# A change to a kernel

A Trainium2 kernel in Tile. Each change is traced through the code before it is run; then its result is given, and at the end why.

## The inputs

The reference program's inputs, by name, type and shape:

~~~text
x: float32 [4, 512, 256]
ctx_2048: float32 [4, 1024, 512]
mask_S_fk1: float32 [512]
mask_S_fk0: float32 [512]
L0_xattn_Wq: float32 [256, 1024]
L0_xattn_Wk: float32 [512, 1024]
L0_xattn_Wv: float32 [512, 1024]
L0_xattn_Wo: float32 [1024, 256]
L0_xattn_bo: float32 [256]
L0_xattn_token_indices_A: int32 [2]
L0_xattn_token_indices_B: int32 [2]
L1_xattn_wq: float32 [256, 256]
L1_xattn_wk: float32 [512, 64]
L1_xattn_wv: float32 [512, 64]
L1_xattn_wo: float32 [256, 256]
L1_xattn_norm_w: float32 [256]
L2_xattn_Wq: float32 [256, 1024]
L2_xattn_Wk: float32 [512, 1024]
L2_xattn_Wv: float32 [512, 1024]
L2_xattn_Wo: float32 [1024, 256]
L2_xattn_bo: float32 [256]
L2_xattn_token_indices_A: int32 [2]
L2_xattn_token_indices_B: int32 [2]
L3_xattn_Wq: float32 [256, 1024]
L3_xattn_Wk: float32 [512, 1024]
L3_xattn_Wv: float32 [512, 1024]
L3_xattn_Wo: float32 [1024, 256]
L3_xattn_bo: float32 [256]
L3_xattn_token_indices_A: int32 [2]
L3_xattn_token_indices_B: int32 [2]
~~~

## The kernel

This version passes the check below. Parts that the changes do not touch are left out, as marked.

~~~python
from contextlib import ExitStack
import concourse.bass as bass
import concourse.tile as tile
from concourse import mybir
from concourse.masks import make_identity
from concourse._compat import with_exitstack
FP = mybir.dt.float32
BF = mybir.dt.bfloat16
I32 = mybir.dt.int32
AF = mybir.ActivationFunctionType
ALU = mybir.AluOpType
AX = mybir.AxisListType
PSUM = bass.MemoryType.PSUM
P = 128
B, S, C = 4, 512, 256
T, CT = 1024, 512
NI = S // P
NT = T // P
KC = C // P
KT = CT // P
EPS = 1e-5
SUPPRESS = 20.0
class Group:
    def __init__(self, **kw):
        self.__dict__.update(kw)
        self.masked = self.l != 1
        self.w = {}
        self.rows = [slice(64 * j, 64 * (j + 1)) for j in range(2)]
        self.name = f"{self.l}_{self.b}_{self.u}"
def units(b):
    out = []
    for l in range(4):
        for u in range(8):
            out.append(
                Group(l=l, b=b, u=u, p=u, r=u // 2 ^ 1, h=u % 2, first=u == 0, last=u == 7)
            )
    return out
MASKED_TURNS = (
# ... lines 39 to 41 left out
GROUPED_TURNS = (
# ... lines 43 to 45 left out
CONTEXT_STEPS = ((1, 2, 3, 4), (5, 5, 6, 6), (7, 7, 8, 8))
def order():
    batches = [units(b) for b in range(B)]
    steps = []
    for turns in zip(MASKED_TURNS, GROUPED_TURNS):
        steps.append([None if s == "." else batches[int(s)].pop(0) for s in turns])
        assert all(g is None or g.masked == (n == 0) for n, g in enumerate(steps[-1]))
    assert not any(batches)
    return steps
@with_exitstack
def kernel_body(ctx: ExitStack, tc: tile.TileContext, a: dict, out: bass.AP):
    nc = tc.nc
    def pool(name, **kw):
        return ctx.enter_context(tc.tile_pool(name=name, bufs=1, **kw))
# ... lines 60 to 62 left out
    def t_(shape, tag, name, bufs=1, dtype=FP):
        return sb.tile(shape, dtype, tag=tag, name=name, bufs=bufs)
    ps_all = ps.tile([P, 8, S], FP, tag="ps", name="ps")
    given_back = dict.fromkeys(range(8), 0)
    returns = [0]
    tabled = [False]
    class Place:
        def __init__(self, width=2, last=2, among=(4, 5, 6, 7)):
            free = given_back
            if width == 2:
# ... lines 73 to 75 left out
                at = min(whole, key=lambda n: max(free[n], free[n + 1]))
            elif tabled[0] and any(n in free for n in among):
                at = min((n for n in among if n in free), key=lambda n: free[n])
            else:
                at = min(free, key=lambda n: free[n] + (2 if n ^ 1 in free else 0))
            self.banks = range(at, at + width)
            for n in self.banks:
                del free[n]
            self.ap = ps_all[:, at : at + width, :].rearrange("p n q -> p (n q)")
        def back(self, late=0):
            returns[0] += 1
            for n in self.banks:
                given_back[n] = returns[0] + late
    st_all = t_([P, 3, NT + 1, 2 * S], "st", "st")
    sets_free = [0, 1, 2]
    def st_slot(n):
        return st_all[:, n // (NT + 1), n % (NT + 1), :]
    def take_set(g):
        g.set = sets_free.pop(sets_free.index(min(sets_free)))
        g.st = [st_slot((NT + 1) * g.set + t) for t in range(NT)]
        g.mx = st_slot((NT + 1) * g.set + NT)
    def give_set(g):
        sets_free.append(g.set)
    ctx.enter_context(tc.manual_schedule())
    ident = t_([P, P], "ident", "ident")
    make_identity(nc, ident)
    ones = t_([P, P], "ones", "ones")
    nc.vector.memset(ones, 1.0)
    eps = t_([P, 1], "eps", "eps")
    nc.vector.memset(eps, EPS)
    def one_row(j):
        t = ident[:, j : j + 1]
        return t
    part = t_([P, 5], "part", "part")
    for n in range(3):
        nc.vector.tensor_tensor(part[:, n : n + 1], one_row(n), one_row(3 + n), ALU.add)
        nc.vector.tensor_tensor(part[:, n : n + 1], part[:, n : n + 1], one_row(64 + n), ALU.add)
        nc.vector.tensor_tensor(part[:, n : n + 1], part[:, n : n + 1], one_row(67 + n), ALU.add)
    for n in range(2):
        nc.vector.reduce_sum(part[:, 3 + n : 4 + n], ident[:, 3 * n : 3 * n + 3], axis=AX.X)
        rest = t_([P, 1], "rest", f"rest{n}")
        nc.vector.reduce_sum(rest, ident[:, 64 + 3 * n : 64 + 3 * n + 3], axis=AX.X)
        nc.vector.tensor_tensor(part[:, 3 + n : 4 + n], part[:, 3 + n : 4 + n], rest, ALU.add)
    aug_q = t_([P, S], "aug_q", "aug_q", dtype=BF)
    aug_k = {}
    MASKED = (0, 2, 3)
    NX = 4 * len(MASKED)
    FAR = 4.0 * T
    rank = t_([P, NX], "rank", "rank")
    key_rows = {}
    def order_keys():
        tok_i = t_([1, NX], "tok_i", "tok_i", dtype=I32)
        tok_f = t_([P, NX], "tok_f", "tok_f")
        for i, l in enumerate(MASKED):
            for j, n in enumerate("AB"):
                at = 4 * i + 2 * j
                (nc.sync, nc.scalar)[j].dma_start(
                    out=tok_i[:, at : at + 2],
                    in_=a[f"L{l}_xattn_token_indices_{n}"].rearrange("(o n) -> o n", o=1),
                )
        nc.vector.memset(tok_f, 0.0)
        nc.vector.tensor_copy(tok_f[0:1, :], tok_i)
        tok_place = Place(1)
        tok_all = tok_place.ap[:, 0:NX]
        nc.tensor.matmul(tok_all, lhsT=ones, rhs=tok_f, start=True, stop=True)
        def room(n, k=NX):
            return st_slot(17)[:, n * 256 : n * 256 + k]
        def square(n):
            return room(n, NX * NX).rearrange("p (j i) -> p j i", i=NX)
        def of_j(t):
            return t.rearrange("p (j o) -> p j o", o=1).to_broadcast([P, NX, NX])
        def of_i(t):
            return t.rearrange("p (o i) -> p o i", o=1).to_broadcast([P, NX, NX])
        tok, valid, first, far = (st_slot(17)[:, 768 + NX * n : 768 + NX * (n + 1)] for n in range(4))
        pos, key = t_([P, NT], "pos", "pos"), t_([P, NT], "key", "key")
        col, some = t_([P, 1], "col", "col"), t_([P, 4], "some", "some")
        before = square(0)
        nc.gpsimd.iota(
            before, pattern=[[1, NX], [-1, NX]], base=0, channel_multiplier=0,
            allow_small_or_imprecise_dtypes=True,
        )
        nc.gpsimd.iota(
            pos, pattern=[[P, NT]], base=0, channel_multiplier=1, allow_small_or_imprecise_dtypes=True
        )
        nc.vector.tensor_copy(tok, tok_all)
        tok_place.back()
        nc.vector.tensor_scalar(far, tok, 0.0, float(T), ALU.is_lt, ALU.mult)
        nc.vector.tensor_tensor(tok, tok, far, ALU.add)
        nc.vector.tensor_scalar(valid, tok, 0.0, None, ALU.is_ge)
        nc.vector.scalar_tensor_tensor(valid, tok, float(T), valid, ALU.is_lt, ALU.mult)
        same = square(1)
        nc.vector.tensor_tensor(same, of_j(tok), of_i(tok), ALU.is_equal)
        nc.vector.scalar_tensor_tensor(same, before, 0.5, same, ALU.is_gt, ALU.mult)
        nc.vector.tensor_reduce(first, same, AX.X, ALU.max)
        nc.vector.scalar_tensor_tensor(first, first, 0.5, valid, ALU.is_lt, ALU.mult)
        nc.vector.tensor_tensor(same, of_j(tok), of_i(tok), ALU.is_gt)
        nc.vector.tensor_tensor(same, same, of_i(first), ALU.mult)
        nc.vector.reduce_sum(rank, same, axis=AX.X)
        nc.vector.reduce_sum(some[:, 0:1], first, axis=AX.X)
        nc.vector.tensor_tensor(far, tok, rank, ALU.subtract)
        nc.vector.scalar_tensor_tensor(far, far, -FAR, first, ALU.add, ALU.mult)
        nc.vector.tensor_scalar(far, far, FAR, None, ALU.add)
# ... lines 178 to 199 left out
    def load_masks():
        def st_tile(name, shape, _n=[8]):
            _n[0] += 1
            return st_slot(_n[0])[:, 0 : shape[1]]
        m = st_tile("mask", (P, S))
        nc.vector.memset(m, 0.0)
        for j in range(2):
            for n, name in enumerate(("mask_S_fk1", "mask_S_fk0")):
                nc.sync.dma_start(
                    out=m[64 * j + 3 * n : 64 * j + 3 * n + 3, :], in_=a[name].partition_broadcast(3)
                )
        nc.vector.tensor_scalar(m, m, 1.0, SUPPRESS, ALU.subtract, ALU.mult)
        total = st_tile("mask_total", (P, S))
        nc.vector.memset(total, 0.0)
        for n in range(3):
            low = st_tile(f"mask_bf{n}", (P, S)).bitcast(BF)[:, 0:S]
            nc.vector.tensor_copy(low, m)
            wide = st_tile(f"mask_wide{n}", (P, S))
            nc.vector.tensor_copy(wide, low)
            nc.vector.scalar_tensor_tensor(
                total, wide, part[:, n : n + 1], total, ALU.mult, ALU.add
            )
            if n < 2:
                nc.vector.tensor_tensor(m, m, wide, ALU.subtract)
        nc.vector.tensor_copy(aug_q, total)
    def make_keys():
        key = st_slot(15)[:, 0:P]
        nc.gpsimd.iota(
            key, pattern=[[1, P]], base=0, channel_multiplier=0, allow_small_or_imprecise_dtypes=True
        )
        for i, l in enumerate(MASKED):
            at = []
            for j in range(2):
                t = st_slot(15 + i // 2)[:, (1 + 2 * (i % 2) + j) * P : (2 + 2 * (i % 2) + j) * P]
                one, two = (rank[:, 4 * i + 2 * j + n : 4 * i + 2 * j + n + 1] for n in range(2))
                nc.vector.tensor_scalar(t, key, one, None, ALU.is_equal)
                nc.vector.scalar_tensor_tensor(t, key, two, t, ALU.is_equal, ALU.max)
                at.append(t)
            nc.vector.scalar_tensor_tensor(at[0], at[1], 0.5, at[0], ALU.is_lt, ALU.mult)
            nc.vector.tensor_scalar(at[0], at[0], part[:, 3:4], None, ALU.mult)
            aug_k[l] = t_([P, P], f"aug_k{l}", f"aug_k{l}", dtype=BF)
            nc.vector.scalar_tensor_tensor(
                aug_k[l], at[1], part[:, 4:5], at[0], ALU.mult, ALU.add
            )
    columns = {}
    def load_column(name):
        t = t_([P, KC], "col" + name, "col" + name)
        nc.sync.dma_start(out=t, in_=a[name].rearrange("(k p) -> p k", p=P))
        columns[name] = t
    xs = {}
    ctx_kept = {
        b: dr.tile([P, KT, T], FP, tag=f"kept{b}", name=f"kept{b}", bufs=1) for b in range(B)
    }
    ctx_half, ctx_whole = {}, {}
    def new_half(b, n):
        ctx_half[b, n] = t_([P, KT, S], f"ctx{n}", f"ctx{n}_{b}")
    def fetch_half(b, n):
        new_half(b, n)
        nc.sync.dma_start(out=ctx_half[b, n], in_=ctx_kept[b][:, :, n * S : (n + 1) * S])
    def fetch_whole(b):
        at = sets_free.pop(sets_free.index(max(sets_free)))
        ctx_whole[b] = at, st_all[:, at, 0:KT, :]
        nc.sync.dma_start(out=ctx_whole[b][1], in_=ctx_kept[b])
    def drop_whole(b):
        sets_free.append(ctx_whole.pop(b)[0])
    x_all = t_([P, 4, KC, S], "x", "x")
    x_free, x_at = [0, 1, 2, 3], {}
    def new_state(l, b):
        x_at[l, b] = x_free.pop(0)
        xs[l, b] = x_all[:, x_at[l, b]]
        return xs[l, b]
    def drop_state(l, b):
        x_free.append(x_at[l, b])
    def load_parts(b, first):
        at_slot = [-1]
        def raw_tile(name, shape):
            if not first:
                return t_(list(shape), "stage", name)
            at_slot[0] += 1
            return st_slot(at_slot[0]).rearrange("p (i c) -> p i c", i=shape[1])
        def part_x():
            raw = raw_tile(f"xraw{b}", (P, NI, C))
            nc.sync.dma_start(out=raw, in_=a["x"][b].rearrange("(i p) c -> p i c", p=P))
            def rest():
                x = new_state(0, b)
                w = Place()
                m = w.ap
                for kc in range(KC):
                    for i in range(NI):
                        nc.tensor.transpose(
                            m[:, kc * S + i * P : kc * S + (i + 1) * P],
                            raw[:, i, kc * P : (kc + 1) * P], ident,
                        )
                return lambda: (nc.scalar.copy(x, m.rearrange("p (k q) -> p k q", q=S)), w.back())
            return rest
        def part_ctx(n):
# ... lines 296 to 301 left out
            for i in range(2):
                nc.gpsimd.indirect_dma_start(
                    out=raw[:, i, :], out_offset=None,
                    in_=a["ctx_2048"].rearrange("b t c -> (b t) c"),
                    in_offset=bass.IndirectOffsetOnAxis(
                        ap=key_rows[b][:, 2 * n + i : 2 * n + i + 1], axis=0
                    ),
                )
            def rest():
                w = Place()
                m = w.ap
                for k in range(KT):
                    for i in range(2):
                        nc.tensor.transpose(
                            m[:, (2 * k + i) * P : (2 * k + i + 1) * P],
                            raw[:, i, k * P : (k + 1) * P], ident,
                        )
                def evacuate():
                    if first:
                        if n % 2 == 0:
                            new_half(b, n // 2)
                        here = ctx_half[b, n // 2][:, :, n % 2 * 2 * P : (n % 2 + 1) * 2 * P]
                    else:
                        here = st_slot(19 + 2 * (n % 2)).rearrange("p (k q) -> p k q", k=KT)
                    nc.scalar.copy(here, m.rearrange("p (k q) -> p k q", q=2 * P))
                    w.back()
                    nc.sync.dma_start(
                        out=ctx_kept[b][:, :, 2 * n * P : 2 * (n + 1) * P], in_=here
                    )
# ... lines 331 to 333 left out
        return [part_x] + context if first else context + [part_x]
    def w_tile(g, n, kk, bufs):
        return t_([P, kk, P], f"w{n}", f"w{n}_{g.name}", bufs=bufs)
    def load_pair(n, q, halves=(slice(0, 2),), queue=nc.sync):
        g = masked[2 * q]
        w = t_([P, KT, 2 * P], f"w{n}", f"w{n}_{g.name}")
        for j, each in enumerate(masked[2 * q : 2 * q + 2]):
            each.w[n] = w[:, :, j * P : (j + 1) * P]
            each.w[n + "2"] = w
        def part(of):
            at = slice(of.start * P, of.stop * P)
            queue.dma_start(
                out=w[:, :, at],
                in_=a[f"L{g.l}_xattn_W{n}"][:, (g.p + of.start) * P : (g.p + of.stop) * P].rearrange(
                    "(k p) c -> p k c", p=P
                ),
            )
        return [lambda of=of: part(of) for of in halves]
    def load_grouped(g, n):
        if n == "k":
            w = t_([P, NT, P], "v1", f"wk_{g.name}")[:, 0 : KT // 2, :]
        else:
            room = t_([P, S], "o1", f"wv_{g.name}")
            w = room[:, 0 : S // 2]
            g.wqs = [t_([P, KC, P], "wq1", f"wq1_{g.name}")]
            g.wqs.append(room[:, S // 2 : S].rearrange("p (k c) -> p k c", c=P))
        w = w.rearrange("p k c -> p (k c)") if n == "k" else w
        g.w[n] = w.rearrange("p (k c) -> p k c", c=64)
        if n == "v":
            for i in range(2):
                for k in range(KC):
                    nc.sync.dma_start(
                        out=g.wqs[i][:, k, :].rearrange("p (g r) -> p g r", r=32),
                        in_=a["L1_xattn_wq"][k * P : (k + 1) * P, :].rearrange(
                            "p (g r) -> p g r", r=64
                        )[:, :, 32 * i : 32 * (i + 1)],
                    )
        nc.sync.dma_start(
            out=g.w[n], in_=a[f"L1_xattn_w{n}"].rearrange("(k p) c -> p k c", p=P)
        )
    def load_q(g):
        if g.masked:
            g.wq = w_tile(g, "q", KC, 2)
            nc.sync.dma_start(
                out=g.wq,
                in_=a[f"L{g.l}_xattn_Wq"][:, g.p * P : (g.p + 1) * P].rearrange("(k p) c -> p k c", p=P),
            )
    def load_o(g):
        if g.masked or g.u % 4 == 3:
            g.wo = t_([P, C], "wo", f"wo_{g.name}", bufs=4)
        if g.masked:
            nc.sync.dma_start(out=g.wo, in_=a[f"L{g.l}_xattn_Wo"][g.p * P : (g.p + 1) * P, :])
        elif g.u % 4 == 3:
            for i in range(4):
                at = 64 * i + 16 * g.r
                nc.sync.dma_start(out=g.wo[32 * i : 32 * (i + 1), :], in_=a["L1_xattn_wo"][at : at + 32, :])
    kts, qts = ([t_([P, S], f"{n}{h}", f"{n}{h}") for h in range(2)] for n in ("kt1", "qt1"))
    q_kept = [
        [dr.tile([S // 8, S], FP, tag=f"q{r}{h}", name=f"q{r}{h}", bufs=1) for h in range(2)]
        for r in range(4)
    ]
    o_kept = dr.tile([P, S], FP, tag="o_kept", name="o_kept", bufs=1)
    def clear_grouped():
        for h in range(2):
            nc.gpsimd.memset(kts[h], 0.0)
            nc.gpsimd.memset(qts[h], 0.0)
        for r in range(4):
            for h in range(2):
                nc.sync.dma_start(out=q_kept[r][h], in_=qts[h][0:64, :])
    def spare(b, n):
        at = (NT + 1) * ctx_whole[b][0] + KT + n // 2
        return st_slot(at)[:, n % 2 * S : (n % 2 + 1) * S]
    def fetch_queries(g):
        for h in range(2):
            for odd in range(2):
                nc.sync.dma_start(out=qts[h][64 * odd : 64 * (odd + 1), :], in_=q_kept[g.r][h])
    gq = {}
    def k_half(g, n):
        k_part(g, n, 0)
        return k_part(g, n, 1)
    def k_part(g, n, part):
        if not g.masked:
            return k_grouped(g, part)
        if n == 0 and part == 0:
            g.kt = t_([P, T], "kt", f"kt_{g.name}", bufs=2)
        if part == 0:
            g.k_place = Place(1)
        w = g.k_place
        m = w.ap
        for k in (2 * part, 2 * part + 1):
            nc.tensor.matmul(
                m, lhsT=g.w["k"][:, k, :], rhs=ctx_half[g.b, n][:, k, :],
                start=(k == 0), stop=(k == KT - 1),
            )
        if part:
            return lambda: (nc.scalar.copy(g.kt[:, n * 512 : (n + 1) * 512], m), w.back())
    def k_grouped(g, part):
        if part == 0:
            g.k_place = Place(1)
        w = g.k_place
        m = w.ap
        for k in (2 * part, 2 * part + 1):
            for odd in range(2):
                nc.tensor.matmul(
                    m[64 * odd : 64 * (odd + 1), :], lhsT=g.w["k"][:, k, :],
                    rhs=ctx_whole[g.b][1][:, k, :].rearrange("p (i e q) -> p e i q", e=2, q=P)[:, odd],
                    start=(k == 0), stop=(k == KT - 1),
                )
        def evacuate():
            here = spare(g.b, 0)
            nc.scalar.copy(here, m)
            w.back()
            for h in range(2):
                for odd in range(2):
                    for j in range(2):
                        there = 64 * odd + 32 * j
                        at = 64 * odd + 16 * (2 * h + j)
                        nc.sync.dma_start(out=kts[h][there : there + 16, :], in_=here[at : at + 16, :])
        if part:
            return evacuate
    def v_pair(g, n, half):
        if n == 0 and half == 0:
            pair_v = t_([P, NT, 2 * P], "v", f"v_{g.name}")
            for j in range(2):
                masked[g.n + j].v = pair_v[:, :, j * P : (j + 1) * P]
            g.v2 = pair_v
        if half == 0:
            g.v_place = Place(1)
        w = g.v_place
        m = w.ap
        t = 2 * n + half
        for k in range(KT):
            nc.tensor.matmul(
                m[:, half * 2 * P : (half + 1) * 2 * P],
                lhsT=ctx_half[g.b, t // 4][:, k, t % 4 * P : (t % 4 + 1) * P], rhs=g.w["v2"][:, k, :],
                start=(k == 0), stop=(k == KT - 1),
            )
        if half:
            return lambda: (
                nc.scalar.copy(
                    g.v2[:, 2 * n : 2 * n + 2, :], m.rearrange("p (t q) -> p t q", q=2 * P)
                ),
                w.back(),
            )
    early = [True]
    def small(n, shape):
        if early[0] and n == 5:
            return t_([P, KC, S], "xn", f"first{len(turns)}_{len(early)}")
        at = (22 if early[0] else 18) + n
        return st_slot(at).rearrange("p (i c) -> p i c", c=shape)
    def parts_of_context(b):
        a11, a12 = (ctx_half[b, 0][:, 2 * j : 2 * j + 2, :] for j in range(2))
        a21, a22 = (ctx_half[b, 1][:, 2 * j : 2 * j + 2, :] for j in range(2))
        return a11, a12, a21, a22, *(small(n, S) for n in range(4))
    def combine_context(b):
        a11, a12, a21, a22, s1, s2, s3, s4 = parts_of_context(b)
        for out_, x, y, op in (
            (s1, a21, a22, ALU.add), (s2, s1, a11, ALU.subtract),
            (s3, a11, a21, ALU.subtract), (s4, a12, s2, ALU.subtract),
        ):
            nc.gpsimd.tensor_tensor(out_, x, y, op)
    def parts_of_weights(w):
        b11, b12 = (w[:, 0:2, j * P : (j + 1) * P] for j in range(2))
        b21, b22 = (w[:, 2:4, j * P : (j + 1) * P] for j in range(2))
        t = small(4, P)
        return b11, b12, b21, b22, *(t[:, 2 * n : 2 * n + 2, :] for n in range(4))
    def combine_weights(w):
        b11, b12, b21, b22, t1, t2, t3, t4 = parts_of_weights(w)
        for out_, x, y in ((t1, b12, b11), (t2, b22, t1), (t3, b22, b12), (t4, b21, t2)):
            nc.gpsimd.tensor_tensor(out_, x, y, ALU.subtract)
    def seven_products(b, w, is_keys, out_of):
        a11, a12, _, a22, s1, s2, s3, s4 = parts_of_context(b)
        b11, _, b21, b22, t1, t2, t3, t4 = parts_of_weights(w)
        both = small(5, S)
        first, fifth = both[:, 0, :], both[:, 1, :]
        at = {}
        def product(place, left_, right, opens=False, ends=False):
            if opens:
                at[place] = Place(1)
            m = at[place].ap
            n = 0
            for t in range(1 if is_keys else NI):
                q = slice(t * P, (t + 1) * P)
                for k in range(2):
                    nc.tensor.matmul(
                        m if is_keys else m[:, q],
                        lhsT=right[:, k, :] if is_keys else left_[:, k, q],
                        rhs=left_[:, k, :] if is_keys else right[:, k, :],
                        start=opens and n == 0, stop=ends and k == 1 and t == (0 if is_keys else NI - 1),
                        skip_group_check=True,
                    )
                    n += 1
            return m
        def like(t):
            return t if is_keys else t.rearrange("p (t q) -> p t q", q=P)
        def one():
            m = product("a", a11, b11, True)
            return lambda: nc.scalar.copy(first, m)
        def five():
            m = product("e", s1, t1, True)
            return lambda: nc.scalar.copy(fifth, m)
        def six():
            m = product("a", s2, t2)
            return lambda: nc.scalar.copy(at["e"].ap, m)
        def two():
            m = product("f", a12, b21, True, True)
            return lambda: (
                nc.vector.tensor_tensor(out_of(0, 0), like(m), like(first), ALU.add),
                at["f"].back(),
            )
        def seven():
            m = product("a", s3, t3)
            return lambda: nc.scalar.copy(out_of(1, 1), like(m))
        def add_fifth(i):
            nc.gpsimd.tensor_tensor(out_of(i, 1), out_of(i, 1), like(fifth), ALU.add)
        def three():
            m = product("e", s4, b22, ends=True)
            return lambda: (nc.scalar.copy(out_of(0, 1), like(m)), at["e"].back(), add_fifth(0))
        def four():
            m = product("a", a22, t4, ends=True)
            return lambda: (nc.scalar.copy(out_of(1, 0), like(m)), at["a"].back(), add_fifth(1))
        return [(1.75, each) for each in (one, five, six, two, seven, three, four)]
    def fast_keys(one, two):
        def out_of(half, unit):
            if not hasattr(one, "kt"):
                for g in (one, two):
                    g.kt = t_([P, T], "kt", f"kt_{g.name}", bufs=2)
            return (one, two)[unit].kt[:, half * S : (half + 1) * S]
        return seven_products(one.b, one.w["k2"], True, out_of)
    def fast_values(g):
        def out_of(half, unit):
            if not hasattr(g, "v2"):
                pair_v = t_([P, NT, 2 * P], "v", f"v_{g.name}")
                for j in range(2):
                    masked[g.n + j].v = pair_v[:, :, j * P : (j + 1) * P]
                g.v2 = pair_v
            return g.v2[:, NI * half : NI * (half + 1), unit * P : (unit + 1) * P]
        return seven_products(g.b, g.w["v2"], False, out_of)
    def clear_values(g):
        g.v = t_([P, NT, P], "v1", f"v_{g.name}")
        nc.gpsimd.memset(g.v, 0.0)
    def v_quarter(g, n):
        if n == 0:
            g.v_place = Place(1)
        w = g.v_place
        m = w.ap
        for t in range(2 * n, 2 * n + 2):
            for k in range(KT):
                nc.tensor.matmul(
                    m[:, t * 64 : (t + 1) * 64],
                    lhsT=ctx_whole[g.b][1][:, k, t * P : (t + 1) * P], rhs=g.w["v"][:, k, :],
                    start=(k == 0), stop=(k == KT - 1),
                )
        def evacuate():
            v = g.v.rearrange("p t (g d) -> p t g d", d=32)
            nc.scalar.copy(v[:, :, :, 0:16], m.rearrange("p (t g d) -> p t g d", g=4, d=16))
            w.back()
            nc.scalar.copy(
                v[:, :, :, 16:17], ones[:, 0:32].rearrange("p (t g o) -> p t g o", t=8, o=1)
            )
        if n == 3:
            return evacuate
    def project_q(g):
        g.qt = t_([P, S], "qt", f"qt_{g.name}", bufs=2)
        x = xs[g.l, g.b]
        w = Place(1)
        m = w.ap
        for k in range(KC):
            nc.tensor.matmul(m, lhsT=g.wq[:, k, :], rhs=x[:, k, :], start=(k == 0), stop=(k == KC - 1))
        if g.last:
            drop_state(g.l, g.b)
        def evacuate():
            nc.scalar.mul(g.qt, m, 0.125)
            w.back()
        return evacuate
    def grouped_q(g, i):
        x = gq[g.b, "xn"]
        w = Place(1)
        m = w.ap
        for k in range(KC):
            nc.tensor.matmul(m, lhsT=g.wqs[i][:, k, :], rhs=x[:, k, :], start=(k == 0), stop=(k == KC - 1))
        def evacuate():
            here = spare(g.b, 2 + i)
            nc.scalar.mul(here, m, 0.25)
            w.back()
            for r in range(2):
                for n in range(4):
                    at = 32 * n + 16 * r
                    nc.sync.dma_start(
                        out=q_kept[2 * i + r][n // 2][32 * (n % 2) : 32 * (n % 2) + 16, :],
                        in_=here[at : at + 16, :],
                    )
            if i == 0:
                fetch_queries(g)
        return evacuate
    def reciprocal_rows(out_, in_, room):
        turned = room[:, 0:S]
        short = t_([P, S // 32, 1], "short", f"short{len(turns)}")
        turns.append(0)
        nc.vector.transpose(turned, in_)
        nc.vector.reciprocal(short, turned.rearrange("p (c r) -> p c r", r=32)[:, :, 0:1])
        nc.vector.transpose(
            out_.rearrange("p (c r) -> p c r", r=32), short.to_broadcast([P, S // 32, 32])
        )
    turns = []
    def norm_square(b):
        gq[b, "xn"] = t_([P, KC, S], "xn", f"xn{b}")
        nc.scalar.activation(gq[b, "xn"], xs[1, b], AF.Square)
    def rms_norm(b, room):
        x, xn, nw = xs[1, b], gq[b, "xn"], columns["L1_xattn_norm_w"]
        w = Place(1)
        m = w.ap
        for k in range(KC):
            nc.tensor.matmul(m, lhsT=ones, rhs=xn[:, k, :], start=(k == 0), stop=(k == KC - 1))
        def evacuate():
            inv = t_([P, S], "stage", f"inv{b}")
            nc.scalar.activation(inv, m, AF.Sqrt, bias=eps, scale=1.0 / C)
            w.back()
            reciprocal_rows(inv, inv, room)
            for k in range(KC):
                nc.vector.scalar_tensor_tensor(
                    xn[:, k, :], x[:, k, :], nw[:, k : k + 1], inv, ALU.mult, ALU.mult
                )
        return evacuate
    def logits_pair(g, i):
        ws = [Place(), Place()]
        for odd in range(2):
            for j in range(2):
                rows = slice(64 * odd + 32 * j, 64 * odd + 32 * (j + 1))
                nc.tensor.matmul(
                    ws[odd].ap[:, j * S : (j + 1) * S], lhsT=g.kt[rows, i * P : (i + 1) * P],
                    rhs=g.qt[rows, :], start=True, stop=True,
                )
        for odd, w in enumerate(ws):
            t = 2 * i + odd
            nc.scalar.copy(g.st[t], w.ap)
            if tabled[0]:
                w.back()
                block_max(g, t)
            elif t == 0:
                g.mx_place = w
            else:
                w.back()
                top = g.mx_place.ap
                nc.vector.tensor_tensor(top, top, g.st[t], ALU.max)
    def scores(g):
        take_set(g)
        if not tabled[0]:
            g.mx_place = Place()
        for t in range(NT):
            w = g.mx_place if t == 0 and not tabled[0] else Place(last=4)
            m = w.ap
            keys = slice(t * P, (t + 1) * P)
            for j in range(2):
                nc.tensor.matmul(
                    m[:, j * S : (j + 1) * S], lhsT=g.kt[g.rows[j], keys], rhs=g.qt[g.rows[j], :],
                    start=True, stop=t > 0,
                )
            if t == 0:
                for j in range(2):
                    nc.tensor.matmul(
                        m[:, j * S : (j + 1) * S], lhsT=aug_k[g.l][g.rows[j], keys],
                        rhs=aug_q[g.rows[j], :], start=False, stop=True,
                    )
            nc.scalar.copy(g.st[t], m)
            if tabled[0]:
                w.back()
                block_max(g, t)
            elif t:
                w.back()
                top = g.mx_place.ap
                nc.vector.tensor_tensor(top, top, g.st[t], ALU.max)
    def place_out(g, width=1):
        g.place = Place(width)
        g.po, g.psum = g.place.ap[:, 0:S], g.place.ap[:, S:]
    def attend(g, blocks=range(NT)):
        for t in blocks:
# ... lines 711 to 722 left out
    def keep_even(g):
        if g.h == 0:
            gq[g.b, "o"] = t_([P, S], "o1", f"o1_{g.name}")
        nc.scalar.copy(gq[g.b, "o"][64 * g.h : 64 * (g.h + 1), :], g.po[0:64, :])
    def keep_odd(g):
        half = gq[g.b, "o"][64 * g.h : 64 * (g.h + 1), :]
        nc.vector.tensor_tensor(half, half, g.po[64:128, :], ALU.add)
        if g.h == 0:
            g.place.back()
    tops = t_([P, NT, 32], "tops", "tops")
    def over_quarter(out_, of, op):
        nc.vector.tensor_reduce(
            out_, of.rearrange("p (b x) -> p b x", x=32), AX.X, op, apply_transpose=True
        )
    def block_max(g, t):
        over_quarter(tops[:, t, :], g.st[t], ALU.max)
# ... lines 739 to 763 left out
    def max_everywhere(g):
        if not g.masked:
            g.mb = g.mx
        else:
            if not tabled[0]:
                g.mb_place = Place()
            g.mb = g.mb_place.ap
        nc.vector.transpose(
            g.mb.rearrange("p (b r) -> p b r", r=32), g.every.to_broadcast([P, 2 * S // 32, 32])
        )
    def subtract(g, t):
        if not g.masked:
            nc.gpsimd.tensor_tensor(g.st[t], g.st[t], g.mb, ALU.subtract)
            return
        nc.vector.tensor_tensor(g.st[t], g.st[t], g.mb, ALU.subtract)
        if t == NT - 1:
            g.mb_place.back()
    def exponentials(g, t):
        st = g.st[t]
        nc.scalar.activation(st, st, AF.Exp)
        if t == 0 or not g.masked:
            return
        g.acc = g.mx
        if t < g.now:
            running_sum(g, t)
    def sums(g):
        for j in range(2):
            nc.tensor.matmul(
                g.psum[g.rows[j], :], lhsT=ones[:, 0:64], rhs=g.acc[:, j * S : (j + 1) * S],
                start=True, stop=True,
            )
        g.ot = t_([P, S], "ot", f"ot_{g.name}", bufs=3)
# ... lines 796 to 798 left out
        def add(n):
            for j in range(2):
                nc.tensor.matmul(
                    g.psum[g.rows[j], :], lhsT=ones[:, 0:64], rhs=parts_of[n][:, j * S : (j + 1) * S],
                    start=(n == 0), stop=(n == NT - g.now),
                )
# ... lines 805 to 814 left out
    def running_sum(g, t):
        nc.gpsimd.tensor_tensor(g.acc, g.st[0] if t == 1 else g.acc, g.st[t], ALU.add)
    def turn_grouped(g):
        normalise_grouped(g, g.place.ap)
        g.place.back()
# ... lines 820 to 856 left out
    def normalise(g):
        reciprocal_sums(g)
        scale_out(g)
    def sums_beside(g):
        w = Place(1, among=range(8))
        m = w.ap
        for j in range(2):
            nc.tensor.matmul(
                m[g.rows[j], :], lhsT=ones[:, 0:64], rhs=g.acc[:, j * S : (j + 1) * S],
                start=True, stop=True,
            )
        def turned():
            g.ot = t_([P, S], "ot", f"ot_{g.name}", bufs=3)
            reciprocal_rows(g.ot, m, g.ot)
            w.back()
            scale_out(g)
        return turned
    def scale_out(g):
        nc.vector.tensor_tensor(g.ot, g.po, g.ot, ALU.mult)
        g.place.back()
    def project_out(*of):
        g = of[0]
        x, acc = xs[g.l, g.b], xs.get((g.l + 1, g.b))
        opens = acc is None
        if opens and g.masked:
            acc = new_state(g.l + 1, g.b)
        elif opens:
            acc = xs[g.l + 1, g.b] = x
            x_at[g.l + 1, g.b] = x_at[g.l, g.b]
        w = Place()
        m = w.ap
        for k in range(KC):
            for each in of:
                nc.tensor.matmul(
                    m[:, k * S : (k + 1) * S], lhsT=each.wo[:, k * P : (k + 1) * P], rhs=each.ot,
                    start=each is g, stop=each is of[-1],
                )
        y = m.rearrange("p (k q) -> p k q", q=S)
        def add_last(q):
            nc.vector.tensor_tensor(acc[:, :, q], y[:, :, q], acc[:, :, q], ALU.add)
        def add():
            if g is masked[-1]:
                for i in range(0, NI, 2):
                    add_last(slice(i * P, (i + 2) * P))
                    store(g.b, range(i, i + 2))
                left[g.b] = -1
            elif opens and g.masked:
                bo = columns[f"L{g.l}_xattn_bo"]
                for k in range(KC):
# ... lines 906 to 908 left out
            else:
                nc.vector.tensor_tensor(acc, y, x if opens else acc, ALU.add)
            w.back()
        left[g.b] -= len(of)
        return add
    def store(b, blocks=range(NI)):
        x = xs[4, b]
        o = t_([P, NI, C], "stage", f"out{b}_{blocks[0]}")
        w = Place()
        m = w.ap
        for n, i in enumerate(blocks):
            for k in range(KC):
                nc.tensor.transpose(
                    m[:, n * C + k * P : n * C + (k + 1) * P], x[:, k, i * P : (i + 1) * P], ident
                )
        count = len(blocks)
        (nc.vector.tensor_copy if blocks[0] else nc.scalar.copy)(
            o[:, 0:count, :], m[:, 0 : count * C].rearrange("p (i c) -> p i c", c=C)
        )
        if blocks[-1] == NI - 1:
            drop_state(4, b)
        w.back()
        nc.sync.dma_start(
            out=out[b].rearrange("(i p) c -> p i c", p=P)[:, blocks[0] : blocks[-1] + 1, :],
            in_=o[:, 0:count, :],
        )
    steps = order()
    masked = [g for g, _ in steps if g]
    step_of = {(g.l, g.b, g.u): n for n, both in enumerate(steps) for g in both if g}
    for n, g in enumerate(masked):
        g.n, g.ring = n, n % 2
    def at(n):
        return steps[n] if 0 <= n < len(steps) else (None, None)
    def masked_at(n):
        return masked[n] if n < len(masked) else None
    def with_next(g):
        other = masked_at(g.n + 1)
        return other and other is not masked[-1] and (other.l, other.b) == (g.l, g.b)
    def head(g):
        return steps[step_of[1, g.b, 0]][1]
    def share(g):
        g.kt, g.qt = kts[g.h], qts[g.h]
    parts = {}
    for b in range(B):
        first = next(g for g in masked if (g.b, g.l, g.u) == (b, 0, 0))
        for n, part_of in enumerate(load_parts(b, first.n == 0)):
            at_step = -1
            if first.n:
                before = masked[first.n - 2]
                at_step = step_of[before.l, before.b, before.u] - 1
                if n < 4:
                    at_step = CONTEXT_STEPS[b - 1][n]
            parts.setdefault(at_step, []).append(part_of)
    def run(items):
        for _, w in items:
            done = w()
            if callable(done):
                done()
    order_keys()
    rests = [p() for p in parts[-1]]
    g0, g1 = masked[0:2]
    of_k = load_pair("k", 0, (slice(0, 1), slice(1, 2)))
    of_k[0]()
    load_q(g0)
    of_k[1]()
    load_masks()
    make_keys()
    rests[1:1] = [lambda: project_q(g0)]
    rests[4:4] = [lambda: k_half(g0, 0), lambda: load_pair("v", 0, queue=nc.scalar)[0]]
    for w in rests + [lambda: k_half(g0, 1)]:
        w()()
    load_q(g1)
    for l in (0, 2, 3):
        load_column(f"L{l}_xattn_bo")
    load_column("L1_xattn_norm_w")
    clear_grouped()
    def keys(*of):
        return [
            (1.7, lambda h=h, part=part, each=each: k_part(each, h, part))
            for h in range(2 if of[0].masked else 1) for each in of for part in range(2)
        ]
    def values(of):
        if of.masked:
            return [(1.8, lambda n=n, h=h: v_pair(of, n, h)) for n in range(NI) for h in range(2)]
        return [(1.4, lambda n=n: v_quarter(of, n)) for n in range(4)]
    def idle_set(n):
        if n < 10:
            return 0 < n
        return n < len(steps) - 2 and not (
            at(n)[1] or at(n + 1)[1] or at(n + 2)[1] and at(n + 2)[1].first
        )
    combined_of = None
    attended = None
    ready = []
    held = []
    left = {b: 32 - 6 for b in range(B)}
    kept_of = 0
    for n in range(len(steps) + 2):
        g, lam = at(n)
        follows, coming = at(n + 1)
        tabled[0] = bool(lam and coming)
        soon = at(n + 2)[1]
        g1, attended = attended, g
        ending = n >= len(steps) - 2
        rests = [p() for p in parts.get(n, ())] if n >= 0 else []
        kk = []
        if g:
            kk = masked[1:2] if n == 0 else masked[g.n + 1 : g.n + 3] if g.n % 2 else []
        def load_masked():
            nonlocal kept_of
            if g and masked_at(g.n + 2):
                if g.n % 2 == 0:
                    load_pair("k", g.n // 2 + 1)[0]()
                elif g.n > 0:
                    load_pair("v", g.n // 2 + 1)[0]()
                load_q(masked_at(g.n + 2))
            if g1:
                load_o(g1)
            if kk and kk[0].b != kept_of:
                kept_of = kk[0].b
                for h in range(2):
                    fetch_half(kept_of, h)
        def load_others():
            third = at(n + 3)[1]
            if third and third.first:
                load_grouped(third, "k")
            if soon and soon.first:
                load_grouped(soon, "v")
            if coming:
                load_o(coming)
        if n > 0:
            load_masked()
        early[0] = n < 10
        fast_k = n > 0 and bool(kk) and idle_set(n)
        fast_v = bool(g) and g.n % 2 == 0 and idle_set(n)
        if fast_k or fast_v:
            assert 2 in sets_free, n
            combine_weights(kk[0].w["k2"] if fast_k else g.w["v2"])
            fresh = combined_of != (kk[0] if fast_k else g).b
            if fresh:
                combined_of = (kk[0] if fast_k else g).b
                combine_context(combined_of)
        else:
            combined_of = None
        if soon and soon.first:
            fetch_whole(soon.b)
        outs = []
        for each in ready:
            if each.masked and each.u % 2 == 0 and with_next(each):
                held.append(each)
            else:
                outs.append(held + [each] if each.masked else [each])
                if each.masked:
                    held = []
        ready = []
# ... lines 1064 to 1066 left out
        def pass_events(us):
            while events and events[0][0] < us:
                events.pop(0)[2]()
        def behind_exponentials():
            pass_events(99.0)
            while late:
                late.pop(0)()
        def pair(i):
            if i == 0:
                behind_exponentials()
                take_set(coming)
            logits_pair(coming, i)
            if i == NT // 2 - 1:
                max_quarters(coming)
                max_everywhere(coming)
        if coming:
            share(coming)
            if coming.first:
                clear_values(coming)
            elif coming.h == 0:
                fetch_queries(coming)
        by_ones = tabled[0]
# ... lines 1089 to 1091 left out
        if g:
            g.now = NT if masked_at(g.n + 1) else 4
            scores(g)
        if g1 and g:
# ... lines 1096 to 1098 left out
                exponentials(lam, t)
        if g:
            max_quarters(g)
            max_everywhere(g)
        if g1 and g:
            attend(g1)
            give_set(g1)
            if not ending and not by_ones:
                late.append(lambda: normalise(g1))
        elif g1:
            attend_last(g1)
            adds = [project_out(*each) for each in outs]
            outs = []
            reciprocal_rows(g1.ot, g1.psum, g1.mx)
            scale_out(g1)
            for add in adds:
                add()
        if g:
            for t in range(NT):
                events.append((0.7 + 1.2 * t, g, lambda t=t: subtract(g, t)))
                events.append((3.3 + 1.22 * t, g, lambda t=t: exponentials(g, t)))
            if lam:
                for t in range(4, NT):
                    events.append((2.0 * t - 7.5, lam, lambda t=t: exponentials(lam, t)))
            events.sort(key=lambda e: e[0])
        if coming:
            pairs += [((18.0 if coming.first else 12.0) + 2.5 * i, i) for i in range(NT // 2)]
        fill, of_grouped = (
            [
                (1.8 * len(each), lambda each=each: project_out(*each))
                for each in outs if each[0].masked == m
            ]
            for m in (True, False)
        )
        outs = []
        of_queries = []
        if follows and not (follows.l and follows.u == 0):
            of_queries.append((1.7, lambda: project_q(follows)))
        if coming and coming.first:
            of_queries += [(1.7, lambda i=i: grouped_q(coming, i)) for i in range(2)]
        if fast_k:
            of_keys = fast_keys(*kk)
            if fresh:
                of_keys[1:4] = of_keys[3:4] + of_keys[1:3]
            fill = of_keys[:2] + fill + of_keys[2:4] + of_queries + of_keys[4:]
        elif fast_v:
            of_values = fast_values(g)
            if fresh:
                of_values[1:4] = of_values[3:4] + of_values[1:3]
            fill = of_values[:2] + fill + of_queries + of_values[2:]
        else:
            fill += of_queries
            if kk:
                fill += keys(*kk)
        of_values = values(g) if g and g.n % 2 == 0 and not fast_v else []
        before = 2 if by_ones else 4
        fill += of_values[:before] + of_grouped + of_values[before:]
        if lam:
            def attend_grouped():
                while any(of is lam for _, of, _ in events):
                    events.pop(0)[2]()
                lam.v = head(lam).v
                place_out(lam)
                attend(lam)
                give_set(lam)
                late.append(lambda: keep_odd(lam))
                if lam.h == 1:
                    late.append(lambda: turn_grouped(lam))
                return lambda: keep_even(lam)
            total, where = 0.0, 0
            while where < len(fill) and total < (8.0 if by_ones and of_values else 9.5):
                total += fill[where][0]
                where += 1
# ... lines 1172 to 1174 left out
        if soon and soon.first:
            def square():
                behind_exponentials()
                norm_square(soon.b)
# ... lines 1179 to 1181 left out
            fill.append((1.7, lambda: rms_norm(soon.b, room)))
        fill += [(1.0, rest) for rest in rests]
        if coming and coming.first:
            fill += values(coming)
            fill.append((0.0, lambda: drop_whole(coming.b)))
        if follows and follows.l and follows.u == 0:
            fill[-1:-1] = [(1.7, lambda: project_q(follows))]
        if g1 and g and ending:
            def by_products():
                sums(g1)
                return lambda: late.append(
                    lambda: (reciprocal_rows(g1.ot, g1.psum, g1.mx), scale_out(g1))
                )
# ... lines 1195 to 1209 left out
        if lam and lam.u % 4 == 3:
            ready.append(lam)
        if g1 and g1 not in ready:
            ready.append(g1)
        if n == 0:
# ... lines 1215 to 1220 left out
def kernel(**inputs):
# ... lines 1222 to 1228 left out
    for name, value in inputs.items():
        v = _np.ascontiguousarray(value)
        arrays[f"in_{name}_dram"] = v
        args[name] = nc.dram_tensor(
            f"in_{name}_dram", v.shape, _mybir.dt.from_np(v.dtype), kind="ExternalInput"
        ).ap()
    out = nc.dram_tensor("out_0_dram", (B, S, C), _mybir.dt.float32, kind="ExternalOutput").ap()
    with _tile.TileContext(nc) as tc:
# ... lines 1237 to 1240 left out
~~~

## The check

Each version is built for the chip and then run in the instruction-level simulator with its race detector on. The run must end, and the outputs must be finite and agree with the reference within bounds. A version can fail by a data race, a semaphore race, a deadlock, NaN or inf, wrong values, a read of memory that it has not written, or a refusal by the build. The simulator fills memory that was never written with NaN and refuses most reads of bytes that still belong to an earlier tile. Tile gives a tile its slot at its first write; tiles of one tag take their slots in the order in which the code first writes them, while other ready work may be reordered; a deadlock over slots is found when the kernel is built.

## Change 1, to the kernel above

~~~diff
--- before.py
+++ after.py
@@ -123,6 +123,11 @@
     FAR = 4.0 * T
     rank = t_([P, NX], "rank", "rank")
     key_rows = {}
+    def keep_busy(count):
+        w = Place(1)
+        for _ in range(count):
+            nc.tensor.matmul(w.ap[:, 0:P], lhsT=ones, rhs=ones, start=True, stop=True)
+        w.back()
     def order_keys():
         tok_i = t_([1, NX], "tok_i", "tok_i", dtype=I32)
         tok_f = t_([P, NX], "tok_f", "tok_f")
@@ -137,7 +142,9 @@
         nc.vector.tensor_copy(tok_f[0:1, :], tok_i)
         tok_place = Place(1)
         tok_all = tok_place.ap[:, 0:NX]
+        keep_busy(6)
         nc.tensor.matmul(tok_all, lhsT=ones, rhs=tok_f, start=True, stop=True)
+        keep_busy(7)
         def room(n, k=NX):
             return st_slot(17)[:, n * 256 : n * 256 + k]
         def square(n):
@@ -371,8 +378,14 @@
         nc.sync.dma_start(
             out=g.w[n], in_=a[f"L1_xattn_w{n}"].rearrange("(k p) c -> p k c", p=P)
         )
+    first_queries = range(2, 6)
     def load_q(g):
-        if g.masked:
+        if g.n in first_queries:
+            at = 2 * P * (g.n - 2)
+            g.wq = x_all[:, 3].rearrange("p k q -> p (k q)")[:, at : at + 2 * P].rearrange(
+                "p (k c) -> p k c", c=P
+            )
+        elif g.masked:
             g.wq = w_tile(g, "q", KC, 2)
             nc.sync.dma_start(
                 out=g.wq,
@@ -594,7 +607,10 @@
         if n == 3:
             return evacuate
     def project_q(g):
-        g.qt = t_([P, S], "qt", f"qt_{g.name}", bufs=2)
+        if g.n in first_queries:
+            g.qt = x_all[:, g.n // 2, g.n % 2, :]
+        else:
+            g.qt = t_([P, S], "qt", f"qt_{g.name}", bufs=2)
         x = xs[g.l, g.b]
         w = Place(1)
         m = w.ap
@@ -967,15 +983,23 @@
     order_keys()
     rests = [p() for p in parts[-1]]
     g0, g1 = masked[0:2]
-    of_k = load_pair("k", 0, (slice(0, 1), slice(1, 2)))
-    of_k[0]()
-    load_q(g0)
-    of_k[1]()
+    of_first = [g0] + [masked[n] for n in first_queries]
+    for each in of_first:
+        load_q(each)
+    load_pair("v", 0)[0]()
+    for of_k in load_pair("k", 0, (slice(0, 1), slice(1, 2))):
+        of_k()
     load_masks()
     make_keys()
-    rests[1:1] = [lambda: project_q(g0)]
-    rests[4:4] = [lambda: k_half(g0, 0), lambda: load_pair("v", 0, queue=nc.scalar)[0]]
-    for w in rests + [lambda: k_half(g0, 1)]:
+    def two_tiles(n):
+        v_pair(g0, n, 0)
+        return v_pair(g0, n, 1)
+    x_part, *c_parts = rests
+    for w in [
+        x_part, *(lambda each=each: project_q(each) for each in of_first),
+        c_parts[0], lambda: two_tiles(0), c_parts[1], c_parts[2], lambda: k_half(g0, 0),
+        c_parts[3], lambda: two_tiles(1), lambda: k_half(g0, 1),
+    ]:
         w()()
     load_q(g1)
     for l in (0, 2, 3):
@@ -989,7 +1013,8 @@
         ]
     def values(of):
         if of.masked:
-            return [(1.8, lambda n=n, h=h: v_pair(of, n, h)) for n in range(NI) for h in range(2)]
+            opened = 0 if of.n else 2
+            return [(1.8, lambda n=n, h=h: v_pair(of, n, h)) for n in range(opened, NI) for h in range(2)]
         return [(1.4, lambda n=n: v_quarter(of, n)) for n in range(4)]
     def idle_set(n):
         if n < 10:
@@ -1021,7 +1046,8 @@
                     load_pair("k", g.n // 2 + 1)[0]()
                 elif g.n > 0:
                     load_pair("v", g.n // 2 + 1)[0]()
-                load_q(masked_at(g.n + 2))
+                if g.n + 2 not in first_queries:
+                    load_q(masked_at(g.n + 2))
             if g1:
                 load_o(g1)
             if kk and kk[0].b != kept_of:
@@ -1132,7 +1158,7 @@
         )
         outs = []
         of_queries = []
-        if follows and not (follows.l and follows.u == 0):
+        if follows and follows.n not in first_queries and not (follows.l and follows.u == 0):
             of_queries.append((1.7, lambda: project_q(follows)))
         if coming and coming.first:
             of_queries += [(1.7, lambda i=i: grouped_q(coming, i)) for i in range(2)]
~~~

### Trace

1. The hunks in order.
 - `keep_busy(count)`: takes `Place(1)` (one PSUM bank), issues `count` matmuls of `ones` by `ones` into columns 0:128, then gives the place back.
 - `order_keys`: calls `keep_busy(6)` before the `tok_all` matmul and `keep_busy(7)` after it.
 - `first_queries = range(2, 6)` and `load_q`: for n 2 to 5, `g.wq` becomes a view of `x_all[:, 3]`; the old branch becomes `elif g.masked`.
 - `project_q`: for n 2 to 5, `g.qt` is `x_all[:, g.n // 2, g.n % 2, :]` instead of tag "qt".
 - Prologue: weights for n 0, 2, 3, 4, 5, the "v" pair on sync, the "k" pair; then five projections, with value tiles 0 and 1 between context parts and 2 and 3 after the last one.
 - `values`: n starts at 2 when `of.n == 0`.
 - `load_masked` skips `load_q` for n 2 to 5; `of_queries` skips `project_q` for the same units.

2. `keep_busy`. The operands are `ones`, fp32 [128, 128], filled by `nc.vector.memset(ones, 1.0)` earlier. The output is 128 fp32 columns, 512 B of a 2 KiB bank. `Place` does `del free[n]` while `tok_place` holds its bank, so the helper gets another one. Each matmul has `start=True`, which per the Trainium skill's page on PSUM clears bits of that bank and quadrants only, so `tok_all` cannot be disturbed. Nobody reads the result. A later user of the bank through `ps_all` is another access to the same tile, ordered by Tile, and its own first matmul starts with `start=True`. This place closes.

3. Query outputs in `x_all`. n=2 gives [1, 0], n=3 [1, 1], n=4 [2, 0], n=5 [2, 1]; each is [128, 512] fp32, the shape of the old `qt`. `new_state(0, 0)` pops slot 0 for x, so the four writes miss the input. Does a state take slot 1 too soon? Unit 0 enters `ready` at the end of step 1 and is held in step 2; unit 1 enters at the end of step 2, so the pair reaches `project_out` in the fill of step 3. That fill follows `scores(g)` for n=3, the last reader of slot 1, and the overlap within one tile is tracked. The strings of `MASKED_TURNS` are left out, so the count assumes the opening units belong to batch 0. Slot 2 is last read in step 5; who takes it next depends on the same strings. Nothing printed shows a clash.

4. Value tiles. `two_tiles(0)` runs `v_pair(g0, 0, 0)` and `(g0, 0, 1)`: t = 0 and 1, reading `ctx_half[0, 0]` columns 0:256. `c_parts[0]` writes those through `here` for n=0. `two_tiles(1)` has t = 2, 3, columns 256:512, written by `c_parts[1]`, which comes earlier. `k_half(g0, 0)` needs all 512 columns and also follows `c_parts[1]`; `k_half(g0, 1)` follows `c_parts[3]`. `g.w["v2"]` is set and loaded by `load_pair("v", 0)[0]()`. The pair tile is made at n == 0, half == 0, and both units get their `.v`.

5. Are value tiles 4 to 7 still made? `values(g0)` in step 0 yields n = 2, 3, h = 0, 1: four items, t = 4 to 7. `idle_set(0)` is `0 < 0`, false, so `fast_v` is false and this path is the one used. With `before = 4` (or 2) the slices of a four-item list cover it all. Both v_pair halves of a place write separate column ranges, each completed before the next opens. All eight tiles are written once.

6. Query weights: who writes `x_all[:, 3]`? The view itself is sound: `at` = 0, 256, 512, 768, each 256 elements of the 1024 in the slot, shaped [128, 2, 128]. The new branch of `load_q` reads:
 `if g.n in first_queries:` / `at = 2 * P * (g.n - 2)` / `g.wq = x_all[:, 3]...`
 followed by `elif g.masked:` / `g.wq = w_tile(g, "q", KC, 2)` / `nc.sync.dma_start(out=g.wq, ...)`.
 The context lines of the `dma_start` keep their twelve-space indentation, so the call belongs to the `elif` body. For n=2 the first branch runs and ends the function with no transfer; likewise 3, 4 and 5. For n=0 the `elif` runs and loads.

7. Could another line fill the slot? `load_q(each)` in the prologue only assigns the view. In the step loop, `if g.n + 2 not in first_queries` skips steps 0 to 3, which are the calls for these units. `x_all` is otherwise written through `new_state`, whose first pop is slot 0; slot 3 is fourth in `x_free`, and no other state exists in the prologue. There is no memset of `x_all`. Slots 1 and 2 are written by the projections, not slot 3.

8. The read. The prologue list runs `project_q(masked[2])` directly after `project_q(g0)`: `nc.tensor.matmul(m, lhsT=g.wq[:, k, :], rhs=x[:, k, :], ...)` with k=0 takes `x_all` slot 3, elements 0:128. `x_all` as a tile already has its slot, through the copy of x into slot 0, so allocation does not hide the fault. The bytes hold the NaN fill, and nothing in any schedule can write them first, since no such instruction is issued. If the run continued, NaN would reach PSUM, then `g.qt`, scores and outputs.

9. Remaining places. `wq` tag with two buffers now serves n=0, n=1, then n=6 on; fewer tiles than before. "qt" is likewise used less. SBUF does not grow, so no space sum is needed. The hidden parts of `order_keys`, `part_ctx` and the n == 0 tail decide nothing about slot 3 before this read, as `x_all` is defined outside them and its state slots go through `new_state`.

10. Weighing. Steps 2 to 5 leave no fault established. The missing load is certain on every schedule and met in the prologue, at the first matmul of unit 2's query projection. Its nature is a read of never-written memory; NaN in the outputs is the consequence, and would be the report only if the read itself were not flagged. The forecast is a failure by an unwritten read.

Verdict before the run: it reads memory that it has not written, or goes out of bounds (chance of passing: 3 in 100).

### Result

The version read memory that it had not written, or went out of bounds.

~~~text
RuntimeError: Attempt to read data for sbuf tensor x_100 (id: 15) accessed memory that's uninitialized
~~~

## Trying a fix

Step 6 found it, and step 8 names the read: the message's `x_100` fits `x_all`, whose slot 3 supplies `g.wq` to `project_q(masked[2])`; the id 15 adds nothing. The repair must issue the weight transfer for units 2 to 5 too, beneath both branches of `load_q`.

~~~diff
--- before.py
+++ after.py
@@ -388,4 +388,5 @@
         elif g.masked:
             g.wq = w_tile(g, "q", KC, 2)
+        if g.masked:
             nc.sync.dma_start(
                 out=g.wq,
~~~

Each of the four views now receives its 256 columns before the prologue projections, and together they fill the 1024 columns of slot 3 without overlap. No memory is added. The remaining risk is a state taking slot 1 or 2 while queries are still needed there; the printed order has the readers of slot 1 first, but slot 2 rests on left-out turn strings. A pass is likely. Chance of passing: 88 in 100.

The patched version passed the check.

The pass confirms that issuing the transfer under `if g.masked:` cures the fault; the patched version was not run on a chip. It adds no order beyond the missing load and gives up no part of the change. The forecast's "the printed order has the readers of slot 1 first" also rests on the left-out `MASKED_TURNS`, as step 3 says. No hunk was tested alone.

## Why change 1 failed

The rule comes from the check as stated: memory that was never written may as a rule not be read. Tile orders accesses that exist; it cannot supply a missing writer.

Before the change, the `dma_start` stood directly after the only assignment of `g.wq`, so a masked unit could not get its destination without its transfer.

A chip would be harmed too, by the code alone: the projections would multiply by whatever bytes slot 3 held, giving wrong queries (not run).

The trace in hindsight. The forecast of change 1 was right. Steps 6, 7 and 8 decided it, and they hold: the `elif` body holds the transfer, no other writer fills slot 3, and the first reader is in the prologue. Step 3 rests on the left-out strings of `MASKED_TURNS`, and its close for slot 2 is only "Nothing printed shows a clash". The failing run stopped too early to test that; the patched version keeps the query placement and passed, which settles it for the simulator.

To carry over. When a new branch changes a load's destination, check that on that branch the transfer, or another writer of exactly those bytes, is issued before their first read.
